# A change to a kernel

A Trainium2 kernel in raw Bass. Each change is traced through the code before it is run; then its result is given, and at the end why.

## The kernel

This version passes the check below. Parts that the changes do not touch are left out, as marked.

~~~python
from contextlib import ExitStack
import numpy as np
import concourse.bass as bass
from concourse import mybir
ALU = mybir.AluOpType
ACT = mybir.ActivationFunctionType
F32 = mybir.dt.float32
I32 = mybir.dt.int32
U16 = mybir.dt.uint16
BF16 = mybir.dt.bfloat16
AX = mybir.AxisListType
P = 128
D = 128
# ... lines 14 to 16 left out
ROWS = BLOCKS * P
# ... lines 18 to 24 left out
GROUP = 8
SLOTS = 64
RING = SLOTS // GROUP
# ... lines 28 to 30 left out
PAIR_BLOCKS = -(-PAIRS_PAD // P)
PAIR_COLS = PAIR_BLOCKS * P
HEADS = 4
HEAD = D // HEADS
EDGE_DIM = 32
# ... lines 36 to 42 left out
NODES = 5
WINDOWS = ROWS // NODES
CHUNK_W = 4
REGIONS = 4
SPLITS = -(-WINDOWS // CHUNK_W)
REGION = CHUNK_W * 2 * P
KEYS = NODES * BLOCKS
W_WAYS = 4
W_GROUPS = -(-(TILES + WINDOWS - 1) // GROUP)
# ... lines 52 to 60 left out
BANK = 512
# ... lines 62 to 72 left out
    def sb(self, name, shape, dt=F32):
        return self.stack.enter_context(self.nc.sbuf_tensor(name, shape, dt))
# ... lines 75 to 79 left out
    def __init__(self, eng, sem, start=0):
        self.eng, self.sem, self.start, self.n = eng, sem, start, 0
# ... lines 82 to 87 left out
def load_and_record(nc, S, dram, w):
    with ExitStack() as stack:
# ... lines 90 to 96 left out
        filled, loaded, placed = m.sem("filled"), m.sem("loaded"), m.sem("placed")
# ... lines 98 to 100 left out
        blank, raw_in, in_place, turned, kept = m.sem("w_blank"), m.sem("raw_in"), S["w_in_place"], m.sem("w_turned"), m.sem("w_kept")
# ... lines 102 to 144 left out
        def _(act):
# ... lines 146 to 164 left out
            for k, name in enumerate(("L1_gnn_bq", "L1_gnn_bk", "L1_gnn_bv", "L1_gnn_bskip", "L0_gnn_b2", "L1_gnn_b2")):
                act.dma_start(S["b_row"][:, k * D:(k + 1) * D],
                              w[name].rearrange("(a d) -> a d", a=1).to_broadcast([P, D])).then_inc(in_place, 16)
# ... lines 168 to 170 left out
            act.dma_start(dram["attr"][E:EDGES, :], S["zero"][0:EDGES - E, 0:EDGE_DIM]).then_inc(moved, 16)
# ... lines 172 to 176 left out
        def _(dve):
# ... lines 178 to 183 left out
            dve.memset(S["w_e"][:, :], 0.0).then_inc(blank, 1)
# ... lines 185 to 193 left out
            link(dve.tensor_copy(flag_f[:, :], S["ps"][0:1, 0:1]))
# ... lines 195 to 197 left out
            dve.tensor_copy(S["w_l0"][:, :], S["ps"][:, BANK:BANK + 2 * D]).then_inc(kept, 1)
            dve.wait_ge(kept, 1)
        @block.tensor
        def _(pe):
            pe.wait_ge(counted, 1)
            pe.wait_ge(placed, 4)
            pe.matmul(S["ps"][:, 0:1], S["ones"][:, :], nfall[:, :], start=True, stop=True).then_inc(summed, 1)
# ... lines 205 to 208 left out
def sort_by_key(nc, S, name, field, keys, shift):
    with ExitStack() as stack:
# ... lines 211 to 214 left out
        ones = m.sb(name + "_one", [P, TILES])
# ... lines 216 to 223 left out
        STEPS = 5
        block = stack.enter_context(nc.Block())
        @block.vector
        def _(dve):
# ... lines 228 to 237 left out
            with dve.Fori(0, keys) as i:
                step = Chain(dve, order, i * STEPS + done)
                step(dve.tensor_scalar(mask[:, :], key[:, :], k_now[:, 0:1], None, ALU.is_equal))
                dve.tensor_tensor_scan(rank[:, :], ones[:, :], mask[:, :], 0.0, ALU.mult, ALU.add).then_inc(ranked, 1)
                dve.wait_ge(prefixed, i + 1)
                step(dve.tensor_tensor(first[:, :], S["ps"][:, 0:1], total[:, :], ALU.add))
                step(dve.tensor_tensor(total[:, :], S["ps"][:, 1:2], total[:, :], ALU.add))
# ... lines 245 to 252 left out
        def _(pe):
            with pe.Fori(0, keys) as i:
# ... lines 255 to 257 left out
                pe.matmul(S["ps"][:, 1:2], S["ones"][:, :], last, start=True, stop=True).then_inc(prefixed, 1)
def scatter_records(nc, S, name, target, attr_from=None, attr_to=None):
    with ExitStack() as stack:
# ... lines 261 to 265 left out
        sent = [m.sem(f"{name}_sent{h}") for h in range(2)]
# ... lines 267 to 271 left out
        def _(pool):
            def one_round(i, again):
                for h in range(2):
                    if again:
                        pool.wait_ge(sent[h], i * per)
# ... lines 277 to 286 left out
                    for j in range(h * SCAT, (h + 1) * SCAT):
                        pool.indirect_dma_start(
                            out=target, out_offset=bass.IndirectOffsetOnAxis(ap=place[:, j:j + 1], axis=0),
                            in_=carry[:, j * REC:(j + 1) * REC], in_offset=None).then_inc(sent[h], 16)
                        if attr_from is not None:
                            pool.indirect_dma_start(
                                out=attr_to, out_offset=bass.IndirectOffsetOnAxis(ap=place[:, j:j + 1], axis=0),
                                in_=feats[:, j * EDGE_DIM:(j + 1) * EDGE_DIM], in_offset=None).then_inc(sent[h], 16)
# ... lines 295 to 297 left out
            for h in range(2):
                pool.wait_ge(sent[h], SCAT_ROUNDS * per)
        if attr_from is not None:
# ... lines 301 to 305 left out
            def _(sp):
                sp.wait_ge(aside, 16)
                whole = attr_from.rearrange("(p c) d -> p c d", p=P)
                def one_round(i, again):
                    for h in range(2):
                        if again:
                            sp.wait_ge(sent[h], i * per)
                        sp.dma_start(feats[:, h * SCAT * EDGE_DIM:(h + 1) * SCAT * EDGE_DIM].rearrange("p (c d) -> p c d", d=EDGE_DIM),
# ... lines 314 to 331 left out
class Stair:
    def __init__(self, m, S, name, per, pair_blocks, outputs, stored=False):
        self.name, self.per, self.blocks, self.outputs, self.stored = name, per, pair_blocks, outputs, stored
        self.windows = per != P
        self.cols = pair_blocks * P
# ... lines 337 to 339 left out
        self.nodes = m.sb(name + "_nodes", [P, self.cols]) if stored else None
        self.high_i = m.sb(name + "_highi", [P, self.cols], I32) if self.windows else None
        self.high = m.sb(name + "_high", [P, self.cols]) if self.windows else None
# ... lines 343 to 353 left out
        self.split = m.sb(name + "_split", [P, SPLIT_BLOCKS]) if self.windows else None
        self.columns = m.sb(name + "_columns", [P, self.steps_of])
        self.turned_columns = m.sb(name + "_rowsteps", [self.steps_of, P], I32)
def index_stage(nc, S, dram, tag, node_field, records, specs, send=None):
    with ExitStack() as stack:
        m = Memory(nc, stack)
# ... lines 360 to 365 stand in the diff
        got = [m.sem(f"{tag}_got{k}") for k in range(len(stairs))]
        order, built, turned, kept, filed, saved = (m.sem(tag + n) for n in (
            "_order", "_built", "_turned", "_kept", "_filed", "_saved"))
        outputs = [(s, array, what) for s in stairs for array, what in s.outputs]
        iotas = sum(4 if s.windows else 3 for s in stairs)
        block = stack.enter_context(nc.Block())
        def turn_of(n, cols):
            return S["ps"][:, (n % 2) * 4 * BANK:(n % 2) * 4 * BANK + cols]
# ... lines 374 to 395 left out
        def _(sp):
            for k, s in enumerate(stairs):
                sp.wait_ge(listed, k + 1)
                sp.dma_start(S[s.name + "_steps"][0:1, :].rearrange("o (c p) -> o c p", p=P), s.turned_columns[:, :]).then_inc(filed, 16)
            sent = 0
            for n, (s, array, what) in enumerate(outputs):
                if s.stored and what == "local":
                    sp.wait_ge(built, n + 1)
                    sp.dma_start(dram["loc"].rearrange("(b p) e -> p b e", p=P),
# ... lines 405 to 411 stand in the diff
        @block.vector
        def _(dve):
            link = Chain(dve, order)
            def climb_of(s, k):
                blocks = s.blocks
                if s.windows:
                    link(dve.tensor_scalar_mul(s.held[:, 0:SPLIT_BLOCKS], s.split[:, :], float(s.per)))
                    for c in range(SPLIT_BLOCKS):
                        link(dve.tensor_scalar(below[:, :], S["ps"][:, 0:TILES], s.held[:, c:c + 1], 0.0, ALU.is_lt, ALU.add,
                                               accum_out=s.count[:, blocks + c:blocks + c + 1]))
                link(dve.tensor_tensor(s.climb[:, :], s.climb[:, :], S["ps"][:, 0:TILES], ALU.add))
# ... lines 423 to 452 left out
            dve.wait_ge(spread, 1)
# ... lines 454 to 456 left out
            for k, s in enumerate(stairs):
                dve.wait_ge(flipped, k + 1)
                dve.tensor_copy(s.turned_columns[:, :], S["ps"][0:s.steps_of, (3 + 4 * k) * BANK:(3 + 4 * k) * BANK + P]).then_inc(listed, 1)
            n = 0
            for k, s in enumerate(stairs):
# ... lines 462 to 465 left out
                    link(dve.tensor_scalar(s.high_i[:, :], s.high_i[:, :], 7, None, ALU.arith_shift_right))
                    link(dve.tensor_copy(s.high[:, :], s.high_i[:, :]))
                    hv = s.high[:, :].rearrange("p (b e) -> p b e", e=P)
                spread_base = s.base[:, :].unsqueeze(2).to_broadcast([P, s.blocks, P])
                for array, what in s.outputs:
                    w = wide[:, n % 2, 0:s.cols].rearrange("p (b e) -> p b e", e=P)
# ... lines 472 to 478 stand in the diff
                        link(dve.tensor_copy(w, f[:, :, :, 0]))
                    elif what == "low":
                        link(dve.scalar_tensor_tensor(w, hv, -float(P), f[:, :, :, 0], ALU.mult, ALU.add))
                    elif what == "key":
                        link(dve.tensor_tensor(w, f[:, :, :, node_field], spread_base, ALU.subtract))
                        link(dve.scalar_tensor_tensor(w, w, float(BLOCKS), hv, ALU.mult, ALU.add))
                    elif what == "weight":
# ... lines 486 to 491 stand in the diff
        @block.tensor
        def _(pe):
            for lo in range(0, TILES, BANK):
                last = pe.matmul(S["ps"][:, lo:min(lo + BANK, TILES)], S["ones"][0:1, :], S["firsts"][0:1, lo:min(lo + BANK, TILES)],
                                 start=True, stop=True)
            last.then_inc(spread, 1)
            for k, s in enumerate(stairs):
                pe.wait_ge(stepped, k + 1)
                pe.transpose(S["ps"][0:s.steps_of, (3 + 4 * k) * BANK:(3 + 4 * k) * BANK + P], s.columns[:, :], S["ident"][:, :]).then_inc(flipped, 1)
            pe.wait_ge(listed, len(stairs))
            for n, (s, array, what) in enumerate(outputs):
                pe.wait_ge(built, n + 1)
                if n >= 2:
                    pe.wait_ge(kept, n - 1)
                for c in range(s.blocks):
                    last = pe.transpose(turn_of(n, s.cols)[:, c * P:(c + 1) * P], wide[:, n % 2, c * P:(c + 1) * P], S["ident"][:, :])
                last.then_inc(turned, 1)
        @block.scalar
        def _(act):
            for n, (s, array, what) in enumerate(outputs):
                act.wait_ge(turned, n + 1)
                act.activation(array[:, :], turn_of(n, s.cols), ACT.Copy).then_inc(kept, 1)
            act.wait_ge(kept, len(outputs))
def sort_by_block(nc, S, dram):
    DIGITS = ((0, 12, 4096.0), (32, 6, 64.0), (64, 0, 1.0))
    ROWS3 = 96
    PIECES = [(lo, min(lo + BANK, TILES)) for lo in range(0, TILES, BANK)]
    with ExitStack() as stack:
# ... lines 520 to 527 left out
        ones = m.sb("sb_ones", [ROWS3, TILES])
        column = m.sb("sb_column", [ROWS3, TILES])
        through = m.sb("sb_through", [ROWS3, TILES])
        first = m.sb("sb_first", [ROWS3, 1])
        before = m.sb("sb_before", [ROWS3, 1])
# ... lines 533 to 535 left out
        order, ready, marked, added, asked, told, split, spread, ranked, chose = (m.sem("sb_" + n) for n in (
            "order", "ready", "marked", "added", "asked", "told", "split", "spread", "ranked", "chose"))
        moved, fetched = m.sem("sb_moved"), m.sem("sb_fetched")
        rv = S["rec"][:, :].rearrange("p (c r) -> p c r", r=REC)
        ps = S["ps"]
        block = stack.enter_context(nc.Block())
        def rank(k):
            return ps[:, (2 + 2 * (k % 2)) * BANK:(2 + 2 * (k % 2)) * BANK + TILES]
        @block.vector
        def _(dve):
# ... lines 546 to 557 left out
            for lo, shift, value in DIGITS:
                dve.tensor_scalar_mul(digit_of[lo:lo + 32, :], S["ident"][lo:lo + 32, lo:lo + BLOCKS], value).then_inc(ready, 1)
                dve.memset(before[lo:lo + 32, :], float(EDGES * (lo // 32))).then_inc(ready, 1)
            dve.memset(ones[:, :], 1.0).then_inc(ready, 1)
            dve.wait_ge(ready, 9)
            dve.wait_ge(added, 1)
            link(dve.tensor_copy(column[:, :], ps[0:ROWS3, 0:TILES]))
            link(dve.tensor_tensor_scan(through[:, :], ones[:, :], column[:, :], 0.0, ALU.mult, ALU.add))
            dve.engine_nop().then_inc(asked, 1)
            dve.wait_ge(told, 1)
            link(dve.tensor_tensor(first[:, :], ps[0:ROWS3, 6 * BANK:6 * BANK + 1], before[:, :], ALU.subtract))
# ... lines 569 to 598 left out
        def _(act):
            act.wait_ge(ready, 8)
            act.activation(chosen[:, :, :], digit_of[:, :].unsqueeze(2).to_broadcast([ROWS3, BLOCKS, P]), ACT.Copy).then_inc(spread, 1)
        @block.tensor
        def _(pe):
# ... lines 604 to 608 left out
            last.then_inc(added, 1)
# ... lines 610 to 613 left out
            pe.wait_ge(spread, 1)
# ... lines 615 to 622 left out
def send_some(pool, S, dram, first, last):
    for c in range(first, last):
        pool.indirect_dma_start(out=dram["rec_by_src"], out_offset=bass.IndirectOffsetOnAxis(ap=S["pos"][:, c:c + 1], axis=0),
                                in_=S["rec"][:, c * REC:(c + 1) * REC], in_offset=None).then_inc(S["sent"], 16)
def send_records(pool, S, dram, stage):
    first, last = part_of(stage)
    send_some(pool, S, dram, first, last)
    if last == TILES:
        pool.wait_ge(S["sent"], 16 * TILES)
def link_nodes(nc, S, dram):
    WHOLE, REST = divmod(W_GROUPS, W_WAYS)
    MAIN = KEYS // 16 * 16
    with ExitStack() as stack:
# ... lines 636 to 642 left out
        paired, cleared, blank, marked = (m.sem("ln_" + n) for n in ("paired", "cleared", "blank", "marked"))
        heated = [m.sem(f"ln_heated{q}") for q in range(W_WAYS)]
        evicted, saved = ([m.sem(f"ln_{n}{r}") for r in range(REGIONS)] for n in ("evicted", "saved"))
        ps, steps = S["ps"], S["win_steps"]
        block = stack.enter_context(nc.Block())
        @block.gpsimd
        def _(pool):
# ... lines 650 to 652 left out
            for c in range(PAIR_BLOCKS):
                sent = first + 2 * c * part
# ... lines 655 to 665 left out
        def _(dve):
            dve.memset(zero[:, :], 0.0).then_inc(blank, 1)
            dve.memset(ps[:, :], 0.0).then_inc(blank, 1)
            def group(i, q):
                cols = bass.ds(i * (W_WAYS * GROUP) + q * GROUP, GROUP)
                dve.wait_ge(paired, i * W_WAYS + q + 1)
                dve.tensor_tensor(low[:, q, :, 0:P], S["col"][:, :].unsqueeze(1).to_broadcast([P, GROUP, P]),
                                  S["win_lo"][:, cols].unsqueeze(2).to_broadcast([P, GROUP, P]), ALU.is_equal).then_inc(marked, 1)
                dve.tensor_tensor(hot[:, q], S["col"][:, 0:KEYS].unsqueeze(1).to_broadcast([P, GROUP, KEYS]),
                                  S["win_key"][:, cols].unsqueeze(2).to_broadcast([P, GROUP, KEYS]), ALU.is_equal).then_inc(heated[q], 1)
                dve.wait_ge(marked, i * W_WAYS + q + 1)
                dve.tensor_tensor(low[:, q, :, P:2 * P], low[:, q, :, 0:P],
                                  S["win_w"][:, cols].unsqueeze(2).to_broadcast([P, GROUP, P]), ALU.mult).then_inc(heated[q], 1)
# ... lines 679 to 731 left out
def linked_sum(nc, S, dram, tag, which, weights=None, biases=None):
    WAYS = 4
    with ExitStack() as stack:
# ... lines 735 to 738 left out
        cleared, summed, copied, counted = (m.sem(f"{tag}_{n}") for n in ("cleared", "summed", "copied", "counted"))
        ps, half = S["ps"], ROWS // 2
# ... lines 741 to 801 left out
def gather_sum(nc, S, dram, tag, name, table, index, second=None):
    width, WAYS = D, 4
    GROUPS = -(-PAIRS // GROUP)
    TILE_GROUPS = -(-TILES // GROUP)
    WHOLE, REST = divmod(GROUPS, RING)
    back = second is not None
    shift = 0 if back else TILE_GROUPS % RING
    earlier = [0 if back else 16 * sum(min(GROUP, TILES - g * GROUP) for g in range(r, TILE_GROUPS, RING)) for r in range(RING)]
    got, landed = S["got"], S["landed"]
    with ExitStack() as stack:
        m = Memory(nc, stack)
        hot = m.sb(tag + "_hot", [P, WAYS, GROUP, P])
        summed, heated = ([m.sem(f"{tag}_{n}{q}") for q in range(WAYS)] for n in ("summed", "hot"))
        cleared, numbered = m.sem(tag + "_cleared"), m.sem(tag + "_numbered")
        loc, ps = S[name + "_loc"], S["ps"]
        iota = ps[:, 7 * BANK:7 * BANK + P]
        area = ps[:, 7 * BANK + P:7 * BANK + P + PIECE]
        if back:
            y = m.sb(tag + "_y", [P, 2, HW])
            product, biased = m.sem(tag + "_product"), m.sem(tag + "_biased")
            saved = [m.sem(f"{tag}_saved{k}") for k in range(2)]
            s = Stair(m, S, "src", P, PAIR_BLOCKS, None)
            firsts = m.sb("si_firsts", [1, TILES])
            wide = S["rec"][:, 0:2 * PAIR_COLS].rearrange("p (n c) -> p n c", n=2)
# ... lines 826 to 828 left out
            fetched, stored, carried, ready, climbing, tiled, got_rows, stepped, flipped, listed, order, packed, built, flat, placed, filed = (
# ... lines 830 to 1046 left out
        last = dve.bn_stats(S["stats"][:, b, :], t[:, b * D:(b + 1) * D])
# ... lines 1048 to 1050 left out
        last = dve.bn_aggr(S["moments"][:, b, :], S["stats"][:, b, :])
# ... lines 1052 to 1056 left out
        last = dve.tensor_scalar(out_of(b), t[:, b * D:(b + 1) * D], S["moments"][:, b, 0:1],
                                 S["rstd"][:, b:b + 1], ALU.subtract, ALU.mult)
# ... lines 1059 to 1061 left out
def mlp_layer(nc, S, dram, tag, first):
    with ExitStack() as stack:
# ... lines 1064 to 1074 left out
        averaged, turned, kept, hidden, active, product, biased, gelued, rooted, order, normed = (
            m.sem(f"{tag}_{n}") for n in ("averaged", "turned", "kept", "hidden", "active", "product", "biased",
                                          "gelued", "rooted", "order", "normed"))
        ps, half = S["ps"], CW // 2
# ... lines 1079 to 1161 left out
def mlp_and_linked_sum(nc, S, dram, weights, biases):
    WAYS, WIDE = 4, 4
    cuts = [0] + list(range(1, BLOCKS, WIDE)) + [BLOCKS]
    chunks = list(zip(cuts[:-1], cuts[1:]))
    with ExitStack() as stack:
        m = Memory(nc, stack)
        own = m.sb("f_links", [P, WAYS // 2, ROWS])
# ... lines 1169 to 1174 left out
        cleared, summed, turned, kept, hidden, active, product, biased, gelued, varied, rooted, order, normed = (
            m.sem("f_" + n) for n in ("cleared", "summed", "turned", "kept", "hidden", "active", "product", "biased",
                                      "gelued", "varied", "rooted", "order", "normed"))
        ps, half = S["ps"], ROWS // 2
# ... lines 1179 to 1188 left out
        def load(eng, b, lo, hi):
            if b < BLOCKS:
                if b >= WAYS:
                    eng.wait_ge(summed, b - WAYS + 1)
                eng.dma_start(links[b % WAYS][:, lo:hi], table[b * P:(b + 1) * P, lo:hi]).then_inc(landed[b % WAYS], 16)
        @block.sync
        def _(sp):
# ... lines 1196 to 1199 left out
            sp.dma_start(S["ms_b"][:, :], biases[last].rearrange("(a r) h -> a (r h)", a=1).to_broadcast([P, RW])).then_inc(S["ms_loaded"], 16)
# ... lines 1201 to 1205 left out
        def _(act):
            def keep(c):
                act.wait_ge(turned, c + 1)
                act.activation(agg_t[:, 0:width(c)], area(c), ACT.Copy).then_inc(kept, 1)
# ... lines 1210 to 1231 left out
        def _(pe):
# ... lines 1233 to 1238 left out
            def widen(c):
                pe.wait_ge(kept, c + 1)
                pe.matmul(area(c), w1, agg_t[:, 0:width(c)], start=True, stop=True).then_inc(hidden, 1)
            def narrow(c):
# ... lines 1243 to 1245 left out
                last.then_inc(product, 1)
# ... lines 1247 to 1256 left out
            pe.wait_ge(cleared, 1)
# ... lines 1258 to 1266 left out
        def _(dve):
            link = Chain(dve, order)
            dve.memset(ps[:, 0:BLOCKS * D], 0.0).then_inc(cleared, 1)
            dve.memset(var[:, :], 1.0).then_inc(cleared, 1)
            dve.wait_ge(cleared, 2)
            for c, (lo, hi) in enumerate(chunks):
                n, now = hi - lo, t[:, 0:width(c)]
                dve.wait_ge(product, c + 1)
                dve.tensor_tensor(now.rearrange("p (b d) -> p b d", d=D), area(c).rearrange("p (b d) -> p b d", d=D),
                                  b2.unsqueeze(1).to_broadcast([P, n, D]), ALU.add).then_inc(biased, 1)
# ... lines 1277 to 1294 left out
def project(nc, S, dram):
    with ExitStack() as stack:
# ... lines 1297 to 1299 left out
        turned, kept, product, split, drained = (m.sem("qkv_" + n) for n in ("turned", "kept", "product", "split", "drained"))
        saved = [m.sem(f"qkv_saved{k}") for k in range(2)]
        ps = S["ps"]
        outs = ps[:, 2 * BANK:(2 + CHUNK) * BANK].rearrange("p (b n) -> p b n", b=CHUNK)
# ... lines 1304 to 1308 left out
        def _(act):
            for c in range(CHUNKS):
                act.wait_ge(turned, c + 1)
                if c >= 2:
                    act.wait_ge(product, (c - 1) * CHUNK)
                act.activation(x_t[:, c % 2, :], ps[:, 0:CW], ACT.Copy).then_inc(kept, 1)
            act.wait_ge(kept, CHUNKS)
        @block.tensor
        def _(pe):
            def turn(c):
                if c:
                    pe.wait_ge(kept, c)
# ... lines 1321 to 1324 left out
            for c in range(CHUNKS):
                if c + 1 < CHUNKS:
                    turn(c + 1)
                else:
                    pe.wait_ge(kept, c + 1)
                for b in range(CHUNK):
                    if c:
                        pe.wait_ge(drained, (c - 1) * CHUNK + b + 1)
                    pe.matmul(outs[:, b, :], x_t[:, c % 2, b * D:(b + 1) * D], S["w_qkvs"][:, :], start=True, stop=True).then_inc(product, 1)
        @block.vector
        def _(dve):
            for c in range(CHUNKS):
                if c >= 2:
                    dve.wait_ge(saved[c % 2], (c // 2) * 16)
                for b in range(CHUNK):
                    at = (c * CHUNK + b) * D
                    dve.wait_ge(product, c * CHUNK + b + 1)
# ... lines 1342 to 1348 left out
        def _(sp):
            for c in range(CHUNKS):
                sp.wait_ge(split, c + 1)
                sp.dma_start(dram["kv"][c * (CHUNK * P):(c + 1) * (CHUNK * P), :].rearrange("(b p) d -> p b d", p=P),
                             kv[:, c % 2]).then_inc(saved[c % 2], 16)
            for k in range(2):
                sp.wait_ge(saved[k], 16 * ((CHUNKS + 1 - k) // 2))
def scores(nc, S, dram):
    STEP = P // EDGE_DIM
    WAYS = 6
    STEPS = -(-PAIRS // STEP)
    WHOLE, TAIL = divmod(STEPS, WAYS)
    with ExitStack() as stack:
        m = Memory(nc, stack)
        kv = m.sb("sc_kv", [P, WAYS, STEP, 2 * D])
# ... lines 1364 to 1370 stand in the diff
            [m.sem(f"sc_{n}{h}") for h in range(WAYS)] for n in ("landed", "featured", "placed", "turned",
            "kept", "heated", "product", "added", "multiplied", "scored", "saved"))
        spread = [m.sem(f"sc_spread{h}") for h in range(WAYS)]
        cleared = m.sem("sc_cleared")
        ps = S["ps"]
        block = stack.enter_context(nc.Block())
        def size(n):
# ... lines 1378 to 1387 stand in the diff
            return ps[:, (6 + q % 2) * BANK:(6 + q % 2) * BANK + STEP * P]
        def before_last(eng, sems, q, i):
            eng.wait_ge(sems[(q - 2) % WAYS], i + 1 + (q >= 2))
        @block.gpsimd
        def _(pool):
            for n in range(WHOLE * WAYS + TAIL):
                i, q = divmod(n, WAYS)
                pool.wait_ge(added[q], i + 1)
                pool.nop(nofuse=True)
                for j in range(size(n)):
                    c = n * STEP + j
                    pool.indirect_dma_start(out=kv[:, q, j, :], out_offset=None, in_=dram["kv"],
                                            in_offset=bass.IndirectOffsetOnAxis(ap=S["d_src"][:, c:c + 1], axis=0)).then_inc(landed[q], 16)
        @block.sync
        def _(sp):
            for n in range(STEPS):
                i, q = divmod(n, WAYS)
                sp.wait_ge(turned[q], i + 1)
# ... lines 1406 to 1412 stand in the diff
                i, q = divmod(n, WAYS)
                act.wait_ge(turned[q], i + 2)
                before_last(act, product, q, i)
                act.activation(attr_t[:, q % 2, :], turn(q), ACT.Copy).then_inc(kept[q], 1)
            def store(n):
                i, q = divmod(n, WAYS)
                act.wait_ge(added[q], i + 2)
                act.dma_start(dram["ve"][n], kve[:, q, 1, :]).then_inc(saved[q], 16)
            turn_out(0)
            for n in range(STEPS):
                if n + 1 < STEPS:
                    turn_out(n + 1)
                store(n)
            for q in range(WAYS):
# ... lines 1427 to 1434 stand in the diff
            def heat(i, q):
                dve.wait_ge(spread[q], i + 2)
                dve.wait_ge(product[q], i + 1)
                dve.tensor_scalar(hot_t[:, q, :], spread_loc(q), S["part"][:, 0:1], None, ALU.is_equal).then_inc(heated[q], 1)
            def score(i, q, saves, pairs=STEP):
                dve.wait_ge(landed[q], i * (16 * STEP) + 16 * pairs)
                dve.wait_ge(product[q], i + 2)
# ... lines 1442 to 1451 stand in the diff
                                  prod[:, q % 2, :].rearrange("p (k a c) -> p k a c", a=HEADS, c=HEAD), AX.X, ALU.add).then_inc(scored[q], 1)
            def round_of(i, saves):
                heat(i, 0)
                heat(i, 1)
                for q in range(WAYS):
                    if q + 2 < WAYS:
                        heat(i, q + 2)
                    score(i, q, saves)
            round_of(0, None)
            with dve.Fori(1, WHOLE) as i:
                round_of(i, i)
            for q in range(TAIL):
                heat(WHOLE, q)
            for q in range(TAIL):
                score(WHOLE, q, WHOLE, size(WHOLE * WAYS + q))
            for q in range(WAYS):
                dve.wait_ge(scored[q], times(q) + 1)
        @block.tensor
        def _(pe):
            for q in range(WAYS):
                pe.sem_inc(turned[q], 1)
                pe.sem_inc(product[q], 1)
                pe.sem_inc(spread[q], 1)
# ... lines 1475 to 1481 stand in the diff
                    S["dst_steps"][0:1, bass.ds(start + PAIR_COLS, STEP)], engines=[mybir.EngineType.PE], min_val=0,
                    max_val=(BLOCKS - 1) * D, skip_runtime_bounds_check_because="block numbers are counts of blocks")
                pe.wait_ge(featured[q], (i + 1) * 16)
                before_last(pe, kept, q, i)
                pe.transpose(turn(q), attr[:, q, :], S["ident"][:, :]).then_inc(turned[q], 1)
# ... lines 1487 to 1496 stand in the diff
                for q in range(WAYS):
                    step(i, q)
                    if q + 2 < WAYS:
                        spread_row(i, q + 2)
                    else:
                        spread_row(i + 1, q + 2 - WAYS)
            for q in range(TAIL):
                step(WHOLE, q)
                if q + 2 < TAIL:
                    spread_row(WHOLE, q + 2)
def softmax_maxima(nc, S, dram):
    L = PAIRS_PAD
    HR = HEADS * PAIR_BLOCKS
    with ExitStack() as stack:
# ... lines 1511 to 1515 left out
        loc = m.sb("mx_loc", [P, L])
# ... lines 1517 to 1520 left out
        open_b, open_a, open_s = (m.sb("mx_open" + n, [P, L]) for n in ("before", "after", "same"))
# ... lines 1522 to 1528 left out
        turned, kept, stored, loaded, order, asked, told, ready, exped, shared, done = (m.sem("mx_" + n) for n in (
            "turned", "kept", "stored", "loaded", "order", "asked", "told", "ready", "exped", "shared", "done"))
        fronted, noded = m.sem("mx_fronted"), m.sem("mx_noded")
        divided, refilled = ([m.sem(f"mx_{n}{h}") for h in range(HEADS)] for n in ("divided", "refilled"))
        ps = S["ps"]
# ... lines 1534 to 1536 left out
        flat_loc = dram["loc"].rearrange("b e -> (b e)")
        @block.tensor
        def _(pe):
            for n in range(HR):
                h, c = divmod(n, PAIR_BLOCKS)
                if n >= 4:
                    pe.wait_ge(kept, n - 3)
                pe.transpose(ps[:, (n % 4) * BANK:(n % 4) * BANK + P], S["alpha"][:, h, c * P:(c + 1) * P], S["ident"][:, :]).then_inc(turned, 1)
            for way in range(4):
                pe.wait_ge(asked, 2 * way + 1)
                pe.transpose(ps[0:HEADS, 4 * BANK:4 * BANK + P], ends[:, 0:HEADS], S["ident"][:, :])
                pe.transpose(ps[0:HEADS, 4 * BANK + P:4 * BANK + 2 * P], ends[:, HEADS:2 * HEADS], S["ident"][:, :]).then_inc(told, 1)
                pe.wait_ge(asked, 2 * way + 2)
                src = cross[:, 0:P] if way % 2 == 0 else cross[:, 1:P + 1]
                pe.transpose(ps[:, 5 * BANK:5 * BANK + HEADS], src, S["ident"][0:HEADS, 0:HEADS]).then_inc(told, 1)
            for n in range(HR):
# ... lines 1553 to 1557 left out
                pe.transpose(ps[:, (n % 4) * BANK:(n % 4) * BANK + P], turn[:, n, :], S["ident"][:, :]).then_inc(turned, 1)
# ... lines 1559 to 1562 left out
        def _(act):
            for n in range(HR):
                act.wait_ge(turned, n + 1)
                act.activation(turn[:, n, :], ps[:, (n % 4) * BANK:(n % 4) * BANK + P], ACT.Copy,
                               scale=float(HEAD) ** -0.5).then_inc(kept, 1)
# ... lines 1568 to 1570 left out
            for n in range(HR):
                h, c = divmod(n, PAIR_BLOCKS)
                act.wait_ge(turned, HR + n + 1)
                act.activation(S["alpha"][:, h, c * P:(c + 1) * P], ps[:, (n % 4) * BANK:(n % 4) * BANK + P], ACT.Copy).then_inc(done, 1)
            act.wait_ge(done, HR)
        @block.sync
        def _(sp):
# ... lines 1578 to 1580 left out
            for t, a in ((node_b, dram["node"][0:P * L]), (node, dram["node"][1:1 + P * L]),
                         (node_a, dram["node"][2:2 + P * L]), (loc, flat_loc[0:P * L])):
                sp.dma_start(t[:, :], a.rearrange("(p c) -> p c", p=P)).then_inc(noded, 16)
            for h in range(HEADS):
                sp.wait_ge(kept, (h + 1) * PAIR_BLOCKS)
# ... lines 1586 to 1665 left out
def weigh_values(nc, S, dram):
    WAYS, FACED = 6, 3
    OWN = GROUP - FACED
    GROUPS = -(-PAIRS // GROUP)
    WHOLE, REST = divmod(GROUPS, WAYS)
    with ExitStack() as stack:
# ... lines 1672 to 1674 left out
        landed, summed, heated, weighed = ([m.sem(f"wv_{n}{q}") for q in range(WAYS)] for n in ("landed", "summed", "hot", "weighed"))
        away = m.sb("wv_away", [P, 2, FACED, P])
        cleared, numbered, added, apart = (m.sem("wv_" + n) for n in ("cleared", "numbered", "added", "apart"))
        faced = [m.sem(f"wv_faced{q}") for q in range(WAYS)]
        ps = S["ps"]
# ... lines 1680 to 1708 left out
        def _(dve):
# ... lines 1710 to 1712 left out
            def group(i, q):
                cols = bass.ds(start_of(i, q), GROUP)
# ... lines 1715 to 1749 left out
def residual_norm(nc, S, dram, tag, light, out=None):
    with ExitStack() as stack:
# ... lines 1752 to 1756 left out
        varied, rooted, order, normed, saved = (m.sem(f"{tag}_{n}") for n in ("varied", "rooted", "order", "normed", "saved"))
# ... lines 1758 to 1786 left out
        if out is not None:
            @block.sync
            def _(sp):
                whole, cut = (BLOCKS - 1) * P, BLOCKS // 2
                for lo, hi in ((0, cut), (cut, BLOCKS - 1)):
                    sp.wait_ge(normed, hi)
                    sp.dma_start(out[lo * P:hi * P, :].rearrange("(b p) d -> p b d", p=P),
                                 S["x"][:, lo * D:hi * D].rearrange("p (b d) -> p b d", d=D)).then_inc(saved, 16)
                sp.wait_ge(normed, BLOCKS)
                sp.dma_start(out[whole:N, :], S["x"][0:N - whole, (BLOCKS - 1) * D:]).then_inc(saved, 16)
                sp.wait_ge(saved, 48)
def norm_and_messages(nc, S, dram):
    AREAS = 4
    LISTED_AT, FLAT_AT = 3, 5
    with ExitStack() as stack:
        m = Memory(nc, stack)
        y = m.sb("ms_y", [P, 3, HW])
        wide = m.sb("ms_wide", [P, PAIR_COLS])
        tile_rows = m.sb("ms_tiles", [P, PAIR_BLOCKS, P * REC])
        full, rest = divmod(TILES, P)
        turned, kept, product, biased = (m.sem("ms_" + n) for n in ("turned", "kept", "product", "biased"))
        saved = [m.sem(f"ms_saved{k}") for k in range(3)]
        carried, packed, built, flat, placed = (m.sem("ms_" + k) for k in ("carried", "packed", "built", "flat", "placed"))
# ... lines 1810 to 1813 left out
        ps = S["ps"]
# ... lines 1815 to 1819 left out
        def keep_rows(eng, b):
            eng.wait_ge(biased, (b + 1) * PIECES)
            eng.dma_start(dram["y_forward"][b * P:(b + 1) * P, :], y[:, b % 3, :]).then_inc(saved[b % 3], 16)
        @block.sync
        def _(sp):
# ... lines 1825 to 1828 left out
            for k in range(3):
                sp.wait_ge(saved[k], 16 * ((BLOCKS + 2 - k) // 3))
# ... lines 1831 to 1834 left out
        def _(act):
            def keep(c):
                act.wait_ge(turned, c + 1)
                act.activation(S["x_t"][:, c * CW:(c + 1) * CW], ps[:, 0:CW], ACT.Copy).then_inc(kept, 1)
# ... lines 1839 to 1844 left out
            for b in range(BLOCKS):
# ... lines 1846 to 1849 left out
                if b == FLAT_AT:
                    act.wait_ge(flat, 1)
                    act.activation(S["d_msg"][:, :], flattening, ACT.Copy).then_inc(placed, 1)
                if b % 2:
                    keep_rows(act, b)
            act.wait_ge(placed, 1)
        @block.tensor
        def _(pe):
            def turn(c):
                pe.wait_ge(normed, (c + 1) * CHUNK)
                if c:
                    pe.wait_ge(kept, c)
# ... lines 1862 to 1864 left out
            def flatten():
                pe.wait_ge(built, 1)
                for lo in range(0, TILES, P):
                    tall = min(P, TILES - lo)
                    last = pe.transpose(flattening[:, lo:lo + tall], wide[0:tall, lo:lo + P], S["ident"][0:tall, 0:tall])
# ... lines 1870 to 1872 left out
            for b in range(BLOCKS):
                if b % CHUNK == 0:
                    pe.wait_ge(kept, b // CHUNK + 1)
                for k in range(PIECES):
# ... lines 1877 to 1879 left out
                    pe.matmul(area(n), S["x_t"][:, b * D:(b + 1) * D], S["ms_w"][:, k * PIECE:(k + 1) * PIECE],
                              start=True, stop=True).then_inc(product, 1)
# ... lines 1882 to 1886 left out
        def _(dve):
            def list_rows():
                t = tile_rows[:, :, :].rearrange("p b (e r) -> p b e r", r=REC)
                w = wide[:, :].rearrange("p (b e) -> p b e", e=P)
# ... lines 1891 to 1899 left out
            def front(c):
                part = slice(c * CHUNK, (c + 1) * CHUNK)
# ... lines 1902 to 1909 left out
            def back(c):
                part = slice(c * CHUNK, (c + 1) * CHUNK)
# ... lines 1912 to 1921 left out
            for b in range(BLOCKS):
# ... lines 1923 to 1926 left out
                if b >= 3:
                    dve.wait_ge(saved[b % 3], 16 * (b // 3))
                for k in range(PIECES):
                    n = b * PIECES + k
                    dve.wait_ge(product, n + 1)
# ... lines 1932 to 1936 left out
            dve.wait_ge(normed, BLOCKS)
            dve.wait_ge(built, 1)
def gnn_kernel(nc, ins, out):
    def scratch(name, shape, dt=F32):
        return nc.dram_tensor(name, shape, dt, kind="Internal").ap()
    dram = {
# ... lines 1943 to 1949 stand in the diff
    }
    Memory.spent = []
    with ExitStack() as stack:
        m = Memory(nc, stack)
        S = {
            "ident": m.sb("ident", [P, P]), "strict": m.sb("strict", [P, P]), "ones": m.sb("ones", [P, P]),
            "col": m.sb("col", [P, P]), "part": m.sb("part", [P, 1]), "flag": m.sb("flag_i", [1, 1], I32),
            "x": m.sb("x_rows", [P, BLOCKS * D]),
            "dst_loc": m.sb("dst_loc", [P, PAIR_COLS]), "d_src": m.sb("d_src", [P, PAIR_COLS], I32),
            "dst_steps": m.sb("dst_steps", [1, 3 * PAIR_COLS], I32),
            "w_l0": m.sb("w_l0", [P, 2 * D]), "w_qkvs": m.sb("w_qkvs", [P, 4 * D]), "w_l1": m.sb("w_l1", [P, 2, D]),
            "w_e": m.sb("w_e", [P, 4 * D]), "b_col": m.sb("b_col", [P, 2]), "b_row": m.sb("b_row", [P, 6 * D]),
            "rec": m.sb("rec", [P, TILES * REC]), "pos": m.sb("pos", [P, TILES], I32),
            "sent": nc.alloc_semaphore("records_sent"),
            "ps": stack.enter_context(nc.psum_tensor("ps", [P, 8 * BANK], F32)),
        }
        with ExitStack() as first:
# ... lines 1967 to 1969 left out
            S["zero"] = f.sb("zero", [P, EDGE_DIM])
            load_and_record(nc, S, dram, ins)
            unsorted = nc.values_load(S["flag"][0:1, 0:1], min_val=0, max_val=EDGES)
            with nc.If(unsorted > 0):
                for eng in (nc.gpsimd, nc.scalar, nc.tensor, nc.vector, nc.sync):
                    eng.nop(nofuse=True)
# ... lines 1976 to 1994 left out
        with ExitStack() as layer:
            a = Memory(nc, layer)
            S["alpha"] = a.sb("alpha_cols", [P, HEADS, PAIR_COLS])
# ... lines 1998 to 2005 left out
        with ExitStack() as last:
            r = Memory(nc, last)
            S["src_loc"] = r.sb("src_loc", [P, PAIR_COLS])
            S["d_msg"], S["s_msg"] = (r.sb(n, [P, TILES], I32) for n in ("d_msg", "s_msg"))
            S["src_steps"] = r.sb("src_steps", [1, 3 * PAIR_COLS], I32)
# ... lines 2011 to 2038 left out
~~~

## The check

Each version is built for the chip and then run in the instruction-level simulator with its race detector on. The run must end, and the outputs must be finite and agree with the reference within bounds. A version can fail by a data race, a semaphore race, a deadlock, NaN or inf, wrong values, a read of memory that it has not written, or a refusal by the build. The simulator fills memory that was never written with NaN and refuses most reads of bytes that still belong to an earlier tile.

## Change 1, to the kernel above

~~~diff
--- before.py
+++ after.py
@@ -360,6 +360,7 @@
         stairs = [Stair(m, S, *spec) for spec in specs]
         widest = max(s.cols for s in stairs)
         wide = m.sb(tag + "_wide", [P, 2, widest])
+        two = m.sb(tag + "_two", [P, PAIR_COLS], BF16)
         below = m.sb(tag + "_below", [P, TILES])
         ready, spread, tiled, stepped, flipped, listed = (m.sem(tag + n) for n in (
             "_iota", "_spread", "_tiled", "_stepped", "_flipped", "_listed"))
@@ -405,7 +406,8 @@
                                  wide[:, n % 2, 0:s.cols].rearrange("p (b e) -> p b e", e=P)).then_inc(saved, 16)
                     sp.dma_start(dram["node"][1:1 + PAIR_COLS * P].rearrange("(b p e) -> p b e", p=P, e=P),
                                  s.nodes[:, :].rearrange("p (b e) -> p b e", e=P)).then_inc(saved, 16)
-                    sent += 2
+                    sp.dma_start(dram["loc_two"].rearrange("(b p) e -> p b e", p=P), two[:, :].rearrange("p (b e) -> p b e", e=P)).then_inc(saved, 16)
+                    sent += 3
             sp.wait_ge(filed, 16 * len(stairs))
             if sent:
                 sp.wait_ge(saved, 16 * sent)
@@ -472,7 +474,7 @@
                     if n >= 2:
                         dve.wait_ge(turned, n - 1)
                         if s.stored and n - 2 == sum(len(t.outputs) for t in stairs[:k]):
-                            dve.wait_ge(saved, 32)
+                            dve.wait_ge(saved, 48)
                     if what == "local":
                         link(dve.tensor_tensor(w, f[:, :, :, node_field], spread_base, ALU.subtract))
                     elif what == "source":
@@ -486,6 +488,7 @@
                         link(dve.tensor_copy(w, f[:, :, :, 3]))
                     if what == "local" and s.stored:
                         link(dve.tensor_copy(s.nodes[:, :].rearrange("p (b e) -> p b e", e=P), f[:, :, :, node_field]))
+                        link(dve.tensor_copy(two[:, :], wide[:, n % 2, 0:s.cols]))
                     dve.engine_nop().then_inc(built, 1)
                     n += 1
             dve.wait_ge(listed, len(stairs))
@@ -1364,7 +1367,8 @@
         kve = m.sb("sc_kve", [P, WAYS, 2, STEP * D])
         attr = m.sb("sc_attr", [P, WAYS, STEP * EDGE_DIM])
         attr_t = m.sb("sc_attrT", [P, 2, P])
-        locr = m.sb("sc_locr", [1, WAYS, STEP * P])
+        locr = m.sb("sc_locr", [1, WAYS, STEP * P], BF16)
+        one_row = m.sb("sc_ones", [1, P], BF16)
         hot_t = m.sb("sc_hotT", [P, WAYS, STEP * P])
         prod = m.sb("sc_prod", [P, 2, STEP * D])
         landed, featured, placed, turned, kept, heated, product, added, multiplied, scored, saved = (
@@ -1378,10 +1382,11 @@
             return min(STEP, PAIRS - n * STEP)
         def times(q):
             return WHOLE + (q < TAIL)
+        by_pair = ps[:, 0:STEP * BANK].rearrange("p (k c) -> p k c", c=BANK)
         def qe(q):
-            return ps[:, (q % 2) * 2 * BANK:(q % 2) * 2 * BANK + STEP * D]
+            return by_pair[:, :, (q % 2) * D:(q % 2 + 1) * D]
         def feat(q):
-            return ps[:, (q % 2) * 2 * BANK + BANK:(q % 2) * 2 * BANK + BANK + STEP * D]
+            return by_pair[:, :, (2 + q % 2) * D:(3 + q % 2) * D]
         def turn(q):
             return ps[:, (4 + q % 2) * BANK:(4 + q % 2) * BANK + P]
         def spread_loc(q):
@@ -1406,7 +1411,7 @@
                 sp.dma_start(attr[:, q, :].rearrange("p (k d) -> p k d", d=EDGE_DIM),
                              dram["attr_pairs"][n * STEP:(n + 1) * STEP, :, :].rearrange("k e d -> e k d")).then_inc(featured[q], 16)
                 sp.wait_ge(spread[q], i + 1)
-                sp.dma_start(locr[0:1, q, :], dram["loc"][n * STEP:(n + 1) * STEP, :].rearrange("(a k) e -> a (k e)", a=1)).then_inc(placed[q], 16)
+                sp.dma_start(locr[0:1, q, :], dram["loc_two"][n * STEP:(n + 1) * STEP, :].rearrange("(a k) e -> a (k e)", a=1)).then_inc(placed[q], 16)
         @block.scalar
         def _(act):
             def turn_out(n):
@@ -1427,8 +1432,9 @@
                 act.wait_ge(saved[q], 16 * times(q))
         @block.vector
         def _(dve):
+            dve.memset(one_row[:, :], 1.0).then_inc(cleared, 1)
             dve.memset(S["alpha"][:, :, :], 0.0).then_inc(cleared, 1)
-            dve.wait_ge(cleared, 1)
+            dve.wait_ge(cleared, 2)
             for q in range(WAYS):
                 for s in (heated, added, scored, kept):
                     dve.sem_inc(s[q], 1)
@@ -1442,10 +1448,10 @@
                 if saves is not None:
                     dve.wait_ge(saved[q], saves * 16)
                 dve.tensor_tensor(kve[:, q].rearrange("p a (k d) -> p k a d", d=D), kv[:, q].rearrange("p k (a d) -> p k a d", a=2),
-                                  feat(q).rearrange("p (k d) -> p k d", d=D).unsqueeze(2).to_broadcast([P, STEP, 2, D]),
+                                  feat(q).unsqueeze(2).to_broadcast([P, STEP, 2, D]),
                                   ALU.add).then_inc(added[q], 1)
                 dve.wait_ge(added[q], i + 2)
-                dve.tensor_tensor(prod[:, q % 2, :].rearrange("p (k d) -> p k d", d=D), qe(q).rearrange("p (k d) -> p k d", d=D),
+                dve.tensor_tensor(prod[:, q % 2, :].rearrange("p (k d) -> p k d", d=D), qe(q),
                                   kve[:, q, 0, :].rearrange("p (k d) -> p k d", d=D), ALU.mult).then_inc(multiplied[q], 1)
                 dve.wait_ge(multiplied[q], i + 1)
                 dve.tensor_reduce(S["alpha"][:, :, bass.ds(i * (WAYS * STEP) + q * STEP, STEP)].rearrange("p a k -> p k a"),
@@ -1475,7 +1481,7 @@
             def spread_row(i, q):
                 pe.wait_ge(placed[q], (i + 1) * 16)
                 before_last(pe, heated, q, i)
-                pe.matmul(spread_loc(q), S["ones"][0:1, :], locr[0:1, q, :], start=True, stop=True).then_inc(spread[q], 1)
+                pe.matmul(spread_loc(q), one_row[:, :], locr[0:1, q, :], start=True, stop=True).then_inc(spread[q], 1)
             def step(i, q):
                 start = i * (WAYS * STEP) + q * STEP
                 _, cols = nc.values_load_multi_w_load_instructions(
@@ -1487,10 +1493,14 @@
                 before_last(pe, scored, q, i)
                 pe.wait_ge(heated[q], i + 2)
                 for j in range(STEP):
-                    pe.matmul(qe(q)[:, j * D:(j + 1) * D], hot_t[:, q, j * P:(j + 1) * P],
+                    pe.matmul(qe(q)[:, j, :], hot_t[:, q, j * P:(j + 1) * P],
                               S["q"][:, bass.ds(cols[j], D)], start=True, stop=True)
                 pe.wait_ge(kept[q], i + 2)
-                pe.matmul(feat(q), attr_t[:, q % 2, :], S["w_e"][:, :], start=True, stop=True).then_inc(product[q], 1)
+                for j in range(STEP):
+                    own = slice(j * EDGE_DIM, (j + 1) * EDGE_DIM)
+                    last = pe.matmul(feat(q)[:, j, :], attr_t[own, q % 2, :], S["w_e"][own, j * D:(j + 1) * D], start=True, stop=True)
+                last.then_inc(product[q], 1)
+            pe.wait_ge(cleared, 2)
             for q in range(2):
                 spread_row(0, q)
             with pe.Fori(0, WHOLE) as i:
@@ -1943,7 +1953,7 @@
         "rec_by_dst": scratch("rec_by_dst", [EDGES, REC]), "rec_by_src": scratch("rec_by_src", [EDGES, REC]),
         "attr": scratch("attr", [EDGES, EDGE_DIM]), "attr_given": scratch("attr_given", [EDGES, EDGE_DIM]),
         "attr_pairs": scratch("attr_pairs", [PAIR_COLS, P, EDGE_DIM]),
-        "linked": scratch("linked", [2, WINDOWS, KEYS, P]), "loc": scratch("loc", [PAIR_COLS, P]),
+        "linked": scratch("linked", [2, WINDOWS, KEYS, P]), "loc": scratch("loc", [PAIR_COLS, P]), "loc_two": scratch("loc_two", [PAIR_COLS, P], BF16),
         "node": scratch("node", [PAIR_COLS * P + P]), "src_firsts": scratch("src_firsts", [TILES]), "kv": scratch("kv", [ROWS, 2 * D]),
         "ve": scratch("ve", [PAIRS_PAD // 4, P, 4 * D]), "alpha": scratch("alpha", [HEADS, PAIR_COLS, P]),
         "y_forward": scratch("y_forward", [ROWS, HW]), "y_back": scratch("y_back", [ROWS, HW]),
~~~

### Trace

1. The hunks in order.
 - `index_stage`: new SBUF tile `two`, `[P, PAIR_COLS]` BF16.
 - Its sync block: a third DMA, `two` to `dram["loc_two"]`, on `saved`; `sent += 3`.
 - Its vector block: the wait on `saved` goes from 32 to 48; a new copy from `wide` into `two`.
 - `scores`: `locr` becomes BF16; new `one_row`, `[1, P]` BF16.
 - `qe` and `feat` move to slices of `by_pair`, PSUM banks 0 to 3.
 - Sync: the `locr` load reads `loc_two`.
 - Vector: a memset of `one_row`, and `cleared` goes to 2; `feat(q)` and `qe(q)` are used as 3-D views.
 - Tensor: `spread_row` uses `one_row`; four matmuls of 32 rows replace the single `feat` matmul; new `pe.wait_ge(cleared, 2)`.
 - `gnn_kernel`: new DRAM scratch `loc_two`, BF16.

2. Is `two` written before its DMA reads it? `link(dve.tensor_copy(two[:, :], wide[:, n % 2, 0:s.cols]))` stands after the `local` subtraction into the same half of `wide` and before `dve.engine_nop().then_inc(built, 1)`. The sync engine issues the DMA after `sp.wait_ge(built, n + 1)`. `link` is a `Chain` over `order`, whose body is left out; the neighbouring copy to `s.nodes` uses the same form and is carried by the same `built`. The shapes match when the stored stair has `PAIR_BLOCKS` blocks, and the `loc` DMA beside it already moves `s.cols` columns into `[PAIR_COLS, P]`. The write-to-DMA order closes on `built`.

3. Do the counts on `saved` agree? Three DMAs of 16 each make 48. The DVE waits for 48 before `wide[:, n % 2]` is reused two outputs later, where there is an output that late, and the end of the sync block waits for `16 * sent` with `sent = 3`. All three are issued after one `built` value and none needs the later output, so no cycle forms. The full count also means that `loc_two` has landed before the stage ends. With one stored output, 48 can be met only by all three DMAs.

4. Does BF16 spoil the comparison? `locr` holds node minus base. The comparison is against `S["part"]`, the partition number 0 to 127. BF16 has 8 significant bits, so integers up to 256 in magnitude are exact; a larger one rounds to a value of at least 256 in magnitude and still equals no partition number. The product with 1.0 on a single row lands in fp32 PSUM unchanged. Both matmul operands are BF16. The DMA has the same dtype on both sides, so it needs no cast, and the sync queue is legal.

5. Who writes `one_row` before the first `spread_row`? `dve.memset(one_row[:, :], 1.0).then_inc(cleared, 1)` is followed by the memset of `alpha`, also incrementing `cleared`. The tensor engine waits for 2 before `for q in range(2): spread_row(0, q)`. Only both memsets together give 2, so the value is unambiguous, and the DVE needs nothing from the tensor engine first. No deadlock here.

6. Are the four new `feat` matmuls legal and right? `attr_t[own, q % 2, :]` and `S["w_e"][own, j * D:(j + 1) * D]` both start at partitions 0, 32, 64 and 96 with 32 rows. The Trainium skill's TensorE page allows a row tile at these starts. `w_e` is cleared with a memset before being filled, and its shape `[P, 4 * D]` fits one 32-row block per pair. The lines that place the blocks are left out, but a 128-row product with a separate result per pair implies blocks on the diagonal, and those are the slices kept.

7. Do row tiles collide among themselves? Matmul `j` writes `by_pair[:, j, ...]`, with columns stepping by `BANK`, so tile `j` writes bank `j`. Four row tiles, four banks: that hazard is avoided. `start=True` clears bits of the whole bank, but every result is a single matmul and nothing is accumulated later, so the cleared bits harm nothing.

8. Where do `qe` and `feat` now lie? For parity 0, `qe` takes columns 0 to 127 of each of banks 0 to 3, and `feat` takes 256 to 383. For parity 1, `qe` takes 128 to 255 and `feat` 384 to 511. The bytes are disjoint, but both parities occupy all four banks. Before the change, parity 0 had banks 0 and 1 and parity 1 had banks 2 and 3, so consecutive steps used different banks.

9. Do the waits keep the tensor engine's writes of one parity away from the DVE's reads of the other? The gate on `qe` is `before_last(pe, scored, q, i)`, which waits for `scored[(q - 2) % WAYS]` at `i + 1 + (q >= 2)`. `scored` begins at 1 from `dve.sem_inc(s[q], 1)`.
 - First trips, `i = 0`: q = 0 waits `scored[4] >= 1` and q = 1 waits `scored[5] >= 1`, both met by the initial increments. After step 0's `product[0]` reaches 2, `score(0, 0)` may read `feat(0)` and `qe(0)` in banks 0 to 3. Step 1 needs no score at all, so its `qe(1)` matmuls write banks 0 to 3 without regard to that read.
 - Middle trip, `i = 1`, q = 5: the wait is `scored[3] >= 3`, the score of q = 3 in that round. On the DVE, q = 4 has no `heat` before it because `q + 2 < WAYS` is false, so `score(1, 4)` follows `score(1, 3)` at once. Its `product[4]` wait can already be met. The same event that frees step 5 to write banks 0 to 3 lets the DVE go on to read them.
 - Tail: if `TAIL` is 2 or 3, step q = 1 waits for `scored[5]` of the previous round while `score(WHOLE, 0)` may be reading; the same pair of accesses remains.

10. Could another wait order them? `heated[q] >= i + 2` for q = 5 comes from `heat(i, 5)`, issued before `score(i, 3)`, so it does not wait for `score(i, 4)`. `kept[q]` comes from the scalar engine's copy of `turn(q)`. Its own gate is `before_last(act, product, q, i)`, a tensor event, so it does not wait for that score either. `featured` and `placed` come from DMAs. For q from 1 to 5, nothing printed puts `scored[(q - 1) % WAYS]` before step q.

11. Does disjointness of columns excuse this? The skill's PSUM page says that a TensorE write and a VectorE read on one bank and quadrant at once raise `PSUM_COLLISION` even at disjoint columns, and that the hardware neither arbitrates nor stalls. Both accesses here span all 128 partitions, hence every quadrant. The guard has to be by bank, and these waits guard by address.

12. The remaining reads. `feat(q).unsqueeze(2)` gives `[P, STEP, 2, D]` and pairs with `kv` in SBUF; `qe(q)` pairs with `kve` in SBUF. Each instruction has a single PSUM input. The skill's advanced page lets one instruction read several banks. `turn` stays in banks 4 and 5 and `spread_loc` in 6 and 7, outside the new area. `locr` shrinks, and the growth in space is small.

13. Weighing. The BF16 path, its counts and the row tiles close. The move of `qe` and `feat` into shared banks leaves step n + 1's tensor writes and step n's DVE reads in banks 0 to 3 with no order between them, already in the first pair of steps. The forecast is a PSUM bank conflict in `scores`. Some chance of passing remains if overlap at disjoint bytes goes unreported.

Verdict before the run: it fails with a data race (chance of passing: 24 in 100).

### Result

The version failed with a data race.

~~~text
PsumBankConflict: PSUM bank conflict (core 0): DVE READ(ps) and the earlier PE WRITE(ps) both use PSUM bank 0, partitions 0-31, and nothing orders them: the earlier instruction is PE instruction #2406 and engine DVE is only synchronized with PE instructions through #2404.
Prior Instruction I-10166 :  PE Matmult out=[dt.float32@ps_set+128:[[4096, 128], [1, 128]]] in=[dt.float32@q_set:R[PE_tmp_10164][[3200, 128], [1, 128]], dt.float32@sc_hotT_set+512:[[3072, 128], [1, 128]]] start_tensor_calc=True stop_tensor_calc=True tile_size=(128, 128) tile_position=(0, 0) 
Current Instruction I-9836 : DVE TensorTensor wait:S[sc_product0]>=2 out=[dt.float32@sc_kve_set:[[6144, 128], [128, 4], [512, 2], [1, 128]]] in=[dt.float32@sc_kv_set:[[6144, 128], [1, 1024]], dt.float32@ps_set+256:[[4096, 128], [512, 4], [0, 2], [1, 128]]] op=AluOpType.add  update:S[sc_added0]++1
~~~

## Trying a fix

Steps 8, 9 and 11 found this fault. PE's write at `ps_set+128`, from `sc_hotT_set+512`, is `qe(1)`, pair 0. DVE's read at `ps_set+256`, after `sc_product0` reaches 2, is `feat(0)`. Step q must wait for the preceding score; the tail's heats must then be interleaved.

~~~diff
--- before.py
+++ after.py
@@ -1467,7 +1467,9 @@
             with dve.Fori(1, WHOLE) as i:
                 round_of(i, i)
-            for q in range(TAIL):
+            for q in range(min(2, TAIL)):
                 heat(WHOLE, q)
             for q in range(TAIL):
+                if q + 2 < TAIL:
+                    heat(WHOLE, q + 2)
                 score(WHOLE, q, WHOLE, size(WHOLE * WAYS + q))
             for q in range(WAYS):
@@ -1492,4 +1494,5 @@
                 pe.transpose(turn(q), attr[:, q, :], S["ident"][:, :]).then_inc(turned[q], 1)
                 before_last(pe, scored, q, i)
+                pe.wait_ge(scored[(q - 1) % WAYS], i + 1 + (q >= 1))
                 pe.wait_ge(heated[q], i + 2)
                 for j in range(STEP):
~~~

The added wait puts every DVE read of `feat` and `qe` before the next step's writes to banks 0 to 3, and the four row tiles keep separate banks. The counts start from the initial 1. In the old tail, `heat(WHOLE, 3)` could wait on `spread_row` behind a step needing `score(WHOLE, 0)`; interleaving removes that cycle. A second fault hidden in the row tiles or the BF16 rows is the remaining risk. Chance of passing: 85 in 100.

The patched version passed the check.

The run confirms that the new wait orders the accesses the check reported; the patched version was not run on a chip. The patch cures the fault and gives up the overlap of `score` with the next step's `qe` and `feat` matmuls. "the tail's heats must then be interleaved" holds with `TAIL` at 4 or 5, where the old tail would cycle; the value of `TAIL` is left out, and the run by itself does not show that this hunk was needed.

## Why change 1 failed

The deciding rule, given by the Trainium skill's PSUM page and enforced in the message, is exclusion by bank and quadrant, not by address. Before the change each parity had two banks of its own, so a gate two steps back sufficed. By that page a chip could be harmed too: a TensorE write at the same time as a VectorE read there raises `PSUM_COLLISION`, and can return wrong data.

The trace in hindsight. Step 9 decided it: its first trip, where "Step 1 needs no score at all", is the reported pair. Its counts hold: `scored[5] >= 1` at the start and `scored[3] >= 3` for q = 5 at `i = 1`. Step 10's search for another order and the column ranges in step 8 also agree with the code. Step 2 rested partly on the left-out `Chain` body, step 6 on the left-out placing of `w_e`, and step 12's small growth on unprinted sizes. The result settles step 13's doubt: overlap at disjoint columns is reported. The patched version keeps the four row tiles and the BF16 rows, so the check accepts both; no chip run shows either.

To carry over. When a PSUM layout change makes alternating steps share banks, recheck by bank and quadrant every access of one engine in a step against the accesses of the other engines in the neighbouring step, such as a TensorE write against the previous step's VectorE reads: a gate two steps back that suited separate banks does not by itself order them, even where the columns are disjoint.
